# A change to a kernel

A Trainium2 kernel in raw Bass. Each change is traced through the code before it is run; then its result is given, and at the end why.

## The inputs

The reference program's inputs, by name, type and shape:

~~~text
x: float32 [32, 512, 64, 64]
L0_conv_conv1_w: float32 [128, 512]
L0_conv_bn1_g: float32 [128]
L0_conv_bn1_b: float32 [128]
L0_conv_bn1_m: float32 [128]
L0_conv_bn1_v: float32 [128]
L0_conv_q_w: float32 [64, 128]
L0_conv_bnq_g: float32 [64]
L0_conv_bnq_b: float32 [64]
L0_conv_bnq_m: float32 [64]
L0_conv_bnq_v: float32 [64]
L0_conv_k_w: float32 [16, 128]
L0_conv_v_w: float32 [32, 128]
L0_conv_bnv_g: float32 [32]
L0_conv_bnv_b: float32 [32]
L0_conv_bnv_m: float32 [32]
L0_conv_bnv_v: float32 [32]
L0_conv_emb: float32 [16, 15, 15]
L0_conv_bn2_g: float32 [128]
L0_conv_bn2_b: float32 [128]
L0_conv_bn2_m: float32 [128]
L0_conv_bn2_v: float32 [128]
L0_conv_conv3_w: float32 [512, 128]
L0_conv_bn3_g: float32 [512]
L0_conv_bn3_b: float32 [512]
L0_conv_bn3_m: float32 [512]
L0_conv_bn3_v: float32 [512]
~~~

## The kernel

This version passes the check below. Parts that the changes do not touch are left out, as marked.

~~~python
from contextlib import ExitStack
import concourse.bass as bass
from concourse import mybir
F32 = mybir.dt.float32
BF16 = mybir.dt.bfloat16
ALU = mybir.AluOpType
ACT = mybir.ActivationFunctionType
AX_X = mybir.AxisListType.X
P = 128
EPS = 1e-5
# ... lines 11 to 37 stand in the diff
def lambda_block(nc, x, w1, bn1, wq, bnq, wk, wv, bnv, emb, bn2, w3, bn3, out):
    B, C, H, W = x.shape
    N = H * W
    CT = C // P
    MID = w1.shape[0]
    QC = wq.shape[0]
    DK = wk.shape[0]
    DV = wv.shape[0]
    HEADS = QC // DK
    KV = DV + DK
    NCH = N // CHUNK
    HALF = 512
    NBY, NXB = H // BY, W // BX
    XQ = 2
# ... lines 52 to 66 stand in the diff
    with ctx:
        def sb(name, shape, dt=F32):
            return ctx.enter_context(nc.sbuf_tensor(name, shape, dt))
# ... lines 70 to 80 stand in the diff
        w1T = sb("w1T", [P, CT, MID])
        w1e = sb("w1e", [P, CT, MID])
        w3T = sb("w3T", [P, CT, P])
        wqT = sb("wqT", [P, QC])
# ... lines 85 to 92 stand in the diff
        par = sb("par", [P, 4, 8])
        psc = sb("psc", [P, 8])
        pbi = sb("pbi", [P, 8])
        g8 = sb("g8", [P, 4, 8])
        gmean = sb("gmean", [P, CT])
        gtmp = sb("gtmp", [P, CT])
        gve = sb("gve", [P, CT])
        gvar = sb("gvar", [P, CT])
        gsq = sb("gsq", [P, CT])
# ... lines 102 to 119 stand in the diff
        wqr = region[0:QC, o:o + MID]; o += MID
        wkvr = region[0:KV, o:o + MID]; o += MID
        vbb = region[0:DV, o:o + P]; o += P
        NE = len(SPLIT) * DK
        RR = R * R
        emb6 = region[0:NE, o:o + RR]; o += RR
# ... lines 126 to 128 left out
        dlt = region[0:NE, o:o + DK]; o += DK
        Esel = region[0:NE, o:o + 128].bitcast(BF16)[:, 0:RR]; o += 128
        ring = [ctx.enter_context(nc.psum_tensor(f"ring{i}", [P, CHUNK], F32)) for i in range(3)]
        acc = [ctx.enter_context(nc.psum_tensor(f"acc{i}", [P, HALF], F32)) for i in range(2)]
# ... lines 133 to 141 left out
        ring_full = [sem(f"ring_full{i}") for i in range(3)]
        x_in = [sem(f"x_in{j}") for j in range(NCH)]
        res_in = [sem(f"res_in{j}") for j in range(NCH)]
# ... lines 145 to 151 stand in the diff
        nb1_ready = sem("nb1_ready")
        h1_ready = sem("h1_ready")
        qh_ready = sem("qh_ready")
        r1_ready = sem("r1_ready")
        qm_done = sem("qm_done")
        qparts_ready = sem("qparts_ready")
        q_in = sem("q_in")
        vs_ready = sem("vs_ready")
        vx_ready = sem("vx_ready")
        kmax_done = sem("kmax_done")
        kexp_done = sem("kexp_done")
# ... lines 163 to 177 stand in the diff
        LAM_END = lambda_order(False)
        OUT = [f"o{j}.{t}" for j in range(NCH) for t in range(CT)]
        FIRST = len(GN_USES) + len(FRONT)
        PER = len(LAM) + len(FRONT) + len(OUT)
        assert PER % 3 == 0
        class Uses:
# ... lines 184 to 187 left out
            def slot(self, name):
                return (self.start + self.at[name]) % 3
            def full(self, name):
                return self.it * (PER // 3) + (self.start + self.at[name]) // 3 + 1
            def before(self, name):
                n = self.at[name] - 3
                return self.order[n] if n >= 0 else None
        def moved(name, b):
            if name == "cl":
                return cl_ready, b + 1
            if name in GN_USES:
# ... lines 199 to 211 stand in the diff
        def uses_before_loop():
            return Uses(images(GN_USES + FRONT, 0), 0, 0)
        def uses_in_loop(b):
            order = [(name, b + 1 if name in GN_USES else b) for name in LAM]
            return Uses(order + images(FRONT, b + 1) + images(OUT, b), FIRST, b)
        def uses_after_loop():
            return Uses(images(LAM_END + OUT, B - 1), FIRST, B - 1)
        block = ctx.enter_context(nc.Block())
        @block.sync
# ... lines 221 to 263 stand in the diff
                sp.dma_start(X[:, j, :, :], xv[b, :, :, j * CHUNK:(j + 1) * CHUNK]).then_inc(res_in[j], 16)
            for j in range(NCH):
                sp.sem_inc(out_done[j], HEAD)
                load_x(0, j)
            sp.dma_start(w1r, w1).then_inc(setup_in, 16)
            sp.dma_start(w3r, w3.rearrange("(t p) c -> p t c", p=P)).then_inc(setup_in, 16)
            sp.dma_start(wqr, wq).then_inc(setup_in, 16)
            sp.dma_start(wkvr[0:DV, :], wv).then_inc(setup_in, 16)
            sp.dma_start(wkvr[DV:KV, :], wk).then_inc(setup_in, 16)
            for g in range(len(SPLIT)):
                sp.dma_start(emb6[g * DK:(g + 1) * DK, :], emb.rearrange("k a b -> k (a b)")).then_inc(setup_in, 16)
            sp.wait_ge(setup_pool, 1)
            for n, (bn, size) in enumerate([(bn1, MID), (bn2, P), (bnq, QC), (bnv, DV)]):
                for a in range(4):
                    sp.dma_start(par[0:size, a, n:n + 1],
                                 bn[a].rearrange("(p a) -> p a", a=1)).then_inc(setup_in, 16)
            for a in range(4):
                for t in range(CT):
                    sp.dma_start(par[:, a, 4 + t:5 + t],
                                 bn3[a][t * P:(t + 1) * P].rearrange("(p a) -> p a", a=1)).then_inc(setup_in, 16)
# ... lines 284 to 299 stand in the diff
            for j in range(NCH):
                sp.wait_ge(out_done[j], e * (16 * CT) + HEAD)
                reload(e, j)
            during_output(e)
            for j in range(NCH):
                sp.wait_ge(out_done[j], B * 16 * CT + HEAD)
        N_SETUP_IN = 16 * (5 + len(SPLIT) + 16 + 4 * CT)
        @block.tensor
        def _(pe):
            def take(u, name):
                s = u.slot(name)
                prior = u.before(name)
                if prior:
                    pe.wait_ge(*moved(*prior))
                return ring[s], ring_full[s]
            def gn_product(u, b, name):
                if name == "gmean":
                    pe.wait_ge(stats_ready, b * 2 + 1)
                    dst, full = take(u, name)
                    nc.tensor.matmul(dst[:, 0:CT], grp[:, :], mv[:, :, 0], start=True, stop=True).then_inc(full, 1)
                elif name == "gvar":
                    pe.wait_ge(stats_ready, b * 2 + 2)
                    dst, full = take(u, name)
                    nc.tensor.matmul(dst[:, 0:CT], grp[:, :], gve[:, :], start=True, stop=True).then_inc(full, 1)
                else:
# ... lines 325 to 329 left out
                    last.then_inc(full, 1)
            def front(u, b):
                for name in FRONT:
                    kind, j = name[0], int(name[1])
                    if kind == "c":
# ... lines 335 to 337 left out
                        dst, full = take(u, name)
                        for hh in range(CHUNK // HALF):
                            for c in range(CT):
                                last = nc.tensor.matmul(dst[:, hh * HALF:(hh + 1) * HALF], w1e[:, c, :],
                                                        X[:, j, c, hh * HALF:(hh + 1) * HALF],
                                                        start=(c == 0), stop=(c == CT - 1))
                        last.then_inc(full, 1)
                    elif kind == "q":
                        pe.wait_ge(h1_ready, b * NCH + j + 1)
                        dst, full = take(u, name)
                        for hh in range(CHUNK // HALF):
                            last = nc.tensor.matmul(dst[0:QC, hh * HALF:(hh + 1) * HALF], wqT[:, :],
                                                    h1[:, j % 2, hh * HALF:(hh + 1) * HALF], start=True, stop=True)
                        last.then_inc(full, 1)
                    else:
                        dst, full = take(u, name)
                        for i in range(CHUNK // P):
# ... lines 355 to 419 stand in the diff
                        for hh in range(CHUNK // HALF):
                            n0 = j * CHUNK + hh * HALF
                            last = nc.tensor.matmul(dst[:, hh * HALF:(hh + 1) * HALF], w3T[:, t, :],
                                                    h2[:, n0:n0 + HALF], start=True, stop=True)
                        last.then_inc(full, 1)
# ... lines 425 to 434 left out
            nc.tensor.matmul(ring[1][:, P:P + DV], vbb, ident[0:DV, 0:DV], start=True, stop=True).then_inc(setup_pe, 1)
# ... lines 436 to 439 left out
            with pe.Fori(0, B - 1) as b:
                u = uses_in_loop(b)
                lam(u, b, True)
                front(u, b + 1)
                output(u, b)
# ... lines 445 to 454 stand in the diff
            def full(u, name):
                act.wait_ge(ring_full[u.slot(name)], u.full(name))
                return ring[u.slot(name)]
# ... lines 458 to 460 left out
            def front(u, b):
                for name in FRONT:
                    kind, j = name[0], int(name[1])
                    if kind == "c":
                        if j == 0:
                            act.wait_ge(nb1_ready, b + 1)
                        if j >= 2:
                            act.wait_ge(ring_full[u.slot(f"k{j - 2}")], u.full(f"k{j - 2}"))
                        src = full(u, name)
                        nc.scalar.activation(h1[:, j % 2, :], src[:, :], ACT.Relu, bias=nb1[:, 0:1])\
# ... lines 471 to 523 stand in the diff
                def __init__(self, base):
                    self.base, self.n = base, 0
                def __call__(self, ins):
# ... lines 527 to 529 left out
            def full(u, name):
                dve.wait_ge(ring_full[u.slot(name)], u.full(name))
                return ring[u.slot(name)]
            def stats_part(b, n):
# ... lines 534 to 536 left out
                for c in range(CT):
                    last = nc.vector.bn_stats(st[:, c, n, :], X[:, j, c, hh * HALF:(hh + 1) * HALF])
# ... lines 539 to 550 left out
            def gn_mean(chain, u, b):
                src = full(u, "gmean")
                nc.vector.tensor_copy(gmean[:, :], src[:, 0:CT]).then_inc(gmean_ready, 1)
# ... lines 554 to 556 left out
                nc.vector.tensor_tensor(gve[:, :], gtmp[:, :], mv[:, :, 1], ALU.add).then_inc(stats_ready, 1)
            def gn_var(chain, u, b):
                src = full(u, "gvar")
                nc.vector.tensor_scalar(gvar[:, :], src[:, 0:CT], EPS, None, ALU.add).then_inc(gvar_ready, 1)
# ... lines 561 to 563 left out
                for c in range(CT):
                    last = nc.vector.tensor_scalar(w1e[:, c, :], w1T[:, c, :], rstd[:, c:c + 1], None, ALU.mult)
                last.then_inc(w1e_ready, 1)
                chain(nc.vector.tensor_tensor(gtmp[:, :], gmean[:, :], rstd[:, :], ALU.mult))
                chain(nc.vector.tensor_tensor(bnew[:, :], pbi[:, 4:8], gtmp[:, :], ALU.subtract))
            def gn_bias(u, b):
# ... lines 570 to 576 stand in the diff
                    kind, j = name[0], int(name[1])
# ... lines 578 to 586 stand in the diff
                        n = CHUNK // P
                        kv = src[:, 0:n * KV].rearrange("p (n c) -> p n c", c=KV)
                        last = nc.vector.tensor_copy(kS[:, j * n:(j + 1) * n, :], kv[:, :, DV:KV])
                        if j == NCH - 1:
                            chain(last)
# ... lines 592 to 601 stand in the diff
                nc.vector.tensor_tensor(kS[:, :, :], kS[:, :, :],
                                        kst[:, :].unsqueeze(2).to_broadcast([P, PT, DK]),
# ... lines 604 to 622 stand in the diff
                        if n == len(STAT_STEPS) - 1:
                            gn_aggregate(chain, b + 1, last)
                    if with_stats:
                        if GN_AFTER.get(i) == "gmean":
                            gn_mean(chain, u, b + 1)
                        if GN_AFTER.get(i) == "gvar":
# ... lines 629 to 651 stand in the diff
            g, be, m, v = (par[:, a, :] for a in range(4))
            nc.vector.tensor_scalar(v, v, EPS, None, ALU.add).then_inc(setup_dve, 1)
            dve.wait_ge(setup_act, 1)
            chain(nc.vector.reciprocal(g8[:, 0, :], psc[:, :]))
# ... lines 656 to 664 left out
            nc.vector.tensor_copy(vbb, pbi[0:DV, 3:4].to_broadcast([DV, P])).then_inc(setup_scaled, 1)
# ... lines 666 to 669 left out
            nc.vector.tensor_tensor(epart[2], eres, epart[1], ALU.subtract).then_inc(setup_parts, 2)
            dve.wait_ge(setup_pe, 1)
            nc.vector.tensor_copy(w1T[:, :, :].rearrange("p c n -> p (c n)"), ring[0][:, 0:HALF])
            nc.vector.tensor_copy(w3T[:, :, :].rearrange("p c n -> p (c n)"), ring[0][:, HALF:2 * HALF])
            nc.vector.tensor_copy(wqT[:, :], ring[1][:, 0:QC])
# ... lines 675 to 688 stand in the diff
            gn_aggregate(chain, 0, last)
            gn_mean(chain, u, 0)
            gn_var(chain, u, 0)
# ... lines 692 to 711 stand in the diff
            nc.gpsimd.memset(ident[:, :], 0.0).then_inc(setup_pool, 1)
            pool.wait_ge(setup_pool, 2)
            nc.gpsimd.affine_select(out=ident[:, :], in_=ident[:, :], compare_op=ALU.not_equal, fill=1.0, base=0,
                                    pattern=[[-1, P]], channel_multiplier=1).then_inc(setup_pool, 1)
            nc.gpsimd.memset(dlt, 0.0).then_inc(setup_gp, 1)
            n = 1
            for g in range(NPART):
                pool.wait_ge(setup_gp, n)
                nc.gpsimd.affine_select(out=dlt, in_=dlt, compare_op=ALU.not_equal, fill=1.0, base=-g * DK,
                                        pattern=[[-1, DK]], channel_multiplier=1).then_inc(setup_gp, 1)
# ... lines 722 to 727 left out
                                    pattern=[[-CPG, P // CPG], [0, CPG]], channel_multiplier=1).then_inc(setup_gp, 1)
            n += 1
# ... lines 730 to 744 stand in the diff
def kernel(**inputs):
    import numpy as np
# ... lines 747 to 750 left out
    for name in _IN:
        a = np.ascontiguousarray(inputs[name])
        arrays[name + "_dram"] = a
        ap[name.replace("L0_conv_", "")] = nc.dram_tensor(name + "_dram", a.shape, mybir.dt.from_np(a.dtype),
                                                          kind="ExternalInput").ap()
# ... lines 756 to 761 left out
~~~

## The check

Each version is built for the chip and then run in the instruction-level simulator with its race detector on. The run must end, and the outputs must be finite and agree with the reference within bounds. A version can fail by a data race, a semaphore race, a deadlock, NaN or inf, wrong values, a read of memory that it has not written, or a refusal by the build. The simulator fills memory that was never written with NaN and refuses most reads of bytes that still belong to an earlier tile.

## Change 1, to the kernel above

~~~diff
--- before.py
+++ after.py
@@ -11,27 +11,30 @@
 GROUPS = 32
 R = 15
 PAD = (R - 1) // 2
-BY, BX = 4, 8
+BY, BX = 8, 8
 PIX = BY * BX
-WX = BX + R - 1
-TD = 5
+WY, WX = BY + R - 1, BX + R - 1
+WIN = WY * WX
 NT = 4
-KWIN = TD * WX
-LASTD = BY + R - 1 - (NT - 1) * TD
+LASTW = WIN - (NT - 1) * P
 NPART = 3
 SPLIT = [(0, 0), (1, 0), (2, 0), (0, 1), (1, 1), (0, 2)]
 CHUNK = 1024
 STAT_STEPS = [2, 4, 5, 6, 8, 9, 10, 12]
 GN_AFTER = {13: "gmean", 14: "gvar", 15: "bias1"}
-VECTOR_YO = 1
-WGEN_AT = [0, 6, 12, 18]
+ROWS = 2
+PARTS = BY // ROWS
+POOL_TILES = [1, 3, 5, 7, 9, 11, 13]
+SOFTMAX_AFTER = (1, 5)
+VECTOR_PART = 1
+WGEN_AT = [0, 3, 6, 9]
 def front_order():
     return ["c0", "c1", "q0", "k0", "c2", "q1", "k1", "c3", "q2", "k2", "q3", "k3"]
 def lambda_order(with_stats):
-    order = ["cl"] + [f"w0.{yo}" for yo in range(BY)]
+    order = ["cl"] + [f"w0.{part}" for part in range(PARTS)]
     for i in range(16):
         if i < 15:
-            order += [f"w{i + 1}.{yo}" for yo in range(BY)]
+            order += [f"w{i + 1}.{part}" for part in range(PARTS)]
         if with_stats and i in GN_AFTER:
             order.append(GN_AFTER[i])
     return order
@@ -52,15 +55,14 @@
     NQ = NXB // XQ
     NBLK = NBY * XQ
     UNITS = NQ * NT
-    assert MID == P and HEADS * DV == P and HEADS * PIX == P and NCH == 4 and CT == 4 and NQ == 4
-    VROWS = (NBY - 1) * BY + (NT - 1) * TD + 1
-    XROWS = VROWS + TD - 1
+    assert MID == P and HEADS * DV == P and DV == 32 and NCH == 4 and CT == 4 and NQ == 4
+    XM = (H + 2 * PAD + BY - 1) // BY
+    WPAD = W + 2 * PAD
     PT = N // P
     CPG = C // GROUPS
-    KC = KWIN + DK
-    EROWS = NT * TD + BY
-    EOFF = BY * WX
-    SLOTS = 4
+    KC = LASTW + DK
+    ECOLS = WX + BX
+    EOFF = BX * WY
     xv = x.rearrange("b (c p) h w -> b p c (h w)", p=P)
     ov = out.rearrange("b (c p) h w -> b p c (h w)", p=P)
     ctx = ExitStack()
@@ -70,11 +72,12 @@
         def sem(name):
             return ctx.enter_context(nc.semaphore(name))
         X = sb("X", [P, NCH, CT, CHUNK])
-        region = sb("region", [P, 2 * NBLK * P])
+        region = sb("region", [P, 2 * NBLK * HEADS * PIX])
         Q = sb("Q", [len(SPLIT) * DK, HEADS, N], BF16)
         h2 = sb("h2", [P, N])
-        V = sb("V", [P, SLOTS, VROWS * DV])
-        vX = sb("vX", [P, XROWS, DV])
+        V = sb("V", [P, NT, NXB, NBY * DV])
+        vX = sb("vX", [W, BY, XM, DV])
+        vD = nc.dram_tensor("v_windows", (WPAD, WY, NBY * DV), F32, kind="Internal").ap()
         vS = sb("vS", [P, PT, DV])
         kS = sb("kS", [P, PT, DK])
         T = sb("T", [P, CHUNK])
@@ -85,8 +88,9 @@
         wkvT = sb("wkvT", [P, KV])
         grp = sb("grp", [P, P])
         ident = sb("ident", [P, P])
-        Epad = sb("Epad", [len(SPLIT) * DK, EROWS * WX], BF16)
-        Elast = sb("Elast", [len(SPLIT) * DK, PIX, KC], BF16)
+        qD = nc.dram_tensor("q_parts", (QC, NPART, N), BF16, kind="Internal").ap()
+        Epad = sb("Epad", [len(SPLIT) * DK, ECOLS * WY], BF16)
+        Elast = sb("Elast", [len(SPLIT) * DK, PIX, P], BF16)
         vbias = sb("vbias", [P, DV])
         st = sb("st", [P, CT, 2 * NCH, 6])
         mv = sb("mv", [P, CT, 2])
@@ -102,18 +106,19 @@
         rstd = sb("rstd", [P, CT])
         bnew = sb("bnew", [P, CT])
         rcur = sb("rcur", [P, CT])
+        r1cur = sb("r1cur", [P, CT])
         bcur = sb("bcur", [P, CT])
         nb1 = sb("nb1", [P, 1])
         kst = sb("kst", [P, PT])
         clS = sb("clS", [DK, DV])
-        Wt = region[:, :].rearrange("p (u b n) -> p u b n", u=2, n=P)
+        Wt = region[:, :].rearrange("p (u b n) -> p u b n", u=2, n=HEADS * PIX)
         h1 = region[:, 0:2 * CHUNK].rearrange("p (u n) -> p u n", u=2)
-        qp = region[0:QC, 2 * CHUNK:2 * CHUNK + NPART * N // 2].bitcast(BF16).rearrange(
-            "p (a n) -> p a n", a=NPART)
-        r1 = T[0:QC, :]
-        Qv = Q[:, :, :].rearrange("p h (yb yo x) -> p h yb yo x", yo=BY, x=W)
+        q0 = region[0:QC, 2 * CHUNK:2 * CHUNK + N // 2].bitcast(BF16)
+        q12 = region[QC:2 * QC, 2 * CHUNK:2 * CHUNK + N].bitcast(BF16).rearrange("p (a n) -> p a n", a=2)
+        r1 = region[QC:2 * QC, 2 * CHUNK + N:4 * CHUNK + N].rearrange("p (u n) -> p u n", u=2)
+        Qv = Q[:, :, :].rearrange("p h (yb yo xb xo) -> p h xb yb yo xo", yo=BY, xb=NXB, xo=BX)
         h2v = h2[:, :].rearrange("p (y x) -> p y x", x=W)
-        Vv = V[:, :, :].rearrange("p s (y v) -> p s y v", v=DV)
+        Vv = V[:, :, :, :].rearrange("p t xb (yb v) -> p t xb yb v", v=DV)
         o = 0
         w1r = region[:, o:o + C]; o += C
         w3r = region[:, o:o + CT * P].rearrange("p (t n) -> p t n", t=CT); o += CT * P
@@ -145,7 +150,8 @@
         out_done = [sem(f"out_done{j}") for j in range(NCH)]
         stats_ready = sem("stats_ready")
         gmean_ready = sem("gmean_ready")
-        sum_ready = sem("sum_ready")
+        whole_sum = sem("whole_sum")
+        half_sum = sem("half_sum")
         gvar_ready = sem("gvar_ready")
         sqrt_done = sem("sqrt_done")
         w1e_ready = sem("w1e_ready")
@@ -163,15 +169,23 @@
         soft_ready = sem("soft_ready")
         cl_ready = sem("cl_ready")
         content_in = sem("content_in")
-        v_in = [sem(f"v_in{s}") for s in range(SLOTS)]
+        q_out = sem("q_out")
+        v_out = sem("v_out")
+        v_in = sem("v_in")
+        setup_vd = sem("setup_vd")
+        setup_zero = sem("setup_zero")
+        half_relu = sem("half_relu")
+        pool_out = sem("pool_out")
         w_by_act = sem("w_by_act")
         w_by_dve = sem("w_by_dve")
         half_done = sem("half_done")
-        t_ready = sem("t_ready")
         h2_ready = sem("h2_ready")
         out_ready = sem("out_ready")
         dve_link = sem("dve_link")
         HEAD = 1
+        N_VOUT = -(-WY // BY)
+        VEC_TILES = [n for n in range(NCH * CT) if n not in POOL_TILES]
+        NPOOL, NVEC = len(POOL_TILES), len(VEC_TILES)
         GN_USES = ["gmean", "gvar", "bias1"]
         FRONT = front_order()
         LAM = lambda_order(True)
@@ -199,13 +213,17 @@
                 return {"gmean": gmean_ready, "gvar": gvar_ready, "bias1": nb1_ready}[name], b + 1
             kind = name[0]
             if kind == "w":
-                i, yo = (int(a) for a in name[1:].split("."))
-                if yo == VECTOR_YO:
+                i, part = (int(a) for a in name[1:].split("."))
+                if part == VECTOR_PART:
                     return w_by_dve, b * UNITS + i + 1
-                return w_by_act, b * ((BY - 1) * UNITS) + (BY - 1) * i + (yo if yo < VECTOR_YO else yo - 1) + 1
+                before = part if part < VECTOR_PART else part - 1
+                return w_by_act, b * ((PARTS - 1) * UNITS) + (PARTS - 1) * i + before + 1
             if kind == "o":
                 j, t = (int(a) for a in name[1:].split("."))
-                return sum_ready, b * (NCH * CT) + HEAD + j * CT + t + 1
+                n = j * CT + t
+                if n in POOL_TILES:
+                    return half_sum, b * NPOOL + HEAD + POOL_TILES.index(n) + 1
+                return whole_sum, b * NVEC + HEAD + VEC_TILES.index(n) + 1
             return {"c": h1_ready, "q": r1_ready, "k": vs_ready}[kind], b * NCH + int(name[1]) + 1
         def images(order, b):
             return [(name, b) for name in order]
@@ -221,43 +239,44 @@
         def _(sp):
             def load_x(b, j):
                 sp.dma_start(X[:, j, :, :], xv[b, :, :, j * CHUNK:(j + 1) * CHUNK]).then_inc(x_in[j], 16)
-            def load_windows(xb):
-                s = xb % SLOTS
-                x0 = xb * BX - PAD
-                left = max(0, -x0)
-                for d in range(TD):
-                    if left:
-                        sp.dma_start(Vv[d * WX:d * WX + left, s, :, :],
-                                     vX[W:W + left, d:d + VROWS, :]).then_inc(v_in[s], 16)
-                    sp.dma_start(Vv[d * WX + left:(d + 1) * WX, s, :, :],
-                                 vX[x0 + left:x0 + WX, d:d + VROWS, :]).then_inc(v_in[s], 16)
-            def spread_q(b):
-                sp.wait_ge(qparts_ready, b * NCH + NCH)
+            def store_q(b, j):
+                sp.wait_ge(qparts_ready, b * NCH + j + 1)
+                cols = slice(j * CHUNK, (j + 1) * CHUNK)
+                sp.dma_start(qD[:, 0, cols], q0[:, cols]).then_inc(q_out, 16)
+                sp.dma_start(qD[:, 1:NPART, cols], q12[:, :, cols]).then_inc(q_out, 16)
+            def spread(b):
+                sp.wait_ge(vx_ready, b * BY + BY)
+                for a in range(0, WY, BY):
+                    n = min(BY, WY - a)
+                    sp.dma_start(vD[PAD:PAD + W, a:a + n, :],
+                                 vX[:, 0:n, a // BY:a // BY + NBY, :].rearrange("x r m v -> x r (m v)"))\
+                        .then_inc(v_out, 16)
+                sp.wait_ge(q_out, b * (32 * NCH) + 32 * NCH)
                 for g, (a, _e) in enumerate(SPLIT):
-                    for h in range(HEADS):
-                        sp.dma_start(Q[g * DK:(g + 1) * DK, h, :],
-                                     qp[h * DK:(h + 1) * DK, a, :]).then_inc(q_in, 16)
-            def first_windows(b):
-                sp.wait_ge(vx_ready, b * (2 * NCH) + 2 * NCH)
-                for xb in range(SLOTS):
-                    load_windows(xb)
+                    sp.dma_start(Q[g * DK:(g + 1) * DK, :, :],
+                                 qD[:, a, :].rearrange("(h k) n -> k h n", k=DK)).then_inc(q_in, 16)
+                sp.wait_ge(v_out, b * (16 * N_VOUT) + 16 * N_VOUT)
+                row = NBY * DV
+                for t in range(NT):
+                    n = P if t < NT - 1 else LASTW
+                    src = bass.AP(vD.tensor, t * P * row, [[row, n], [BX * WY * row, NXB], [1, row]])
+                    sp.dma_start(V[0:n, t, :, :], src).then_inc(v_in, 16)
             def during_lambda(b, last):
                 sp.wait_ge(cl_ready, b + 1)
-                for s in range(SLOTS):
-                    sp.dma_start(Vv[KWIN:KC, s, (NT - 1) * TD:VROWS:BY, :],
-                                 clS[:, :].unsqueeze(1).to_broadcast([DK, NBY, DV])).then_inc(content_in, 16)
+                sp.dma_start(V[LASTW:KC, NT - 1, :, :].rearrange("k xb (yb v) -> k (xb yb) v", v=DV),
+                             clS[:, :].unsqueeze(1).to_broadcast([DK, NXB * NBY, DV])).then_inc(content_in, 16)
                 if not last:
                     for j in range(NCH):
                         sp.wait_ge(out_done[j], b * (16 * CT) + HEAD)
                         load_x(b + 1, j)
-                for q in range(NQ - SLOTS // XQ):
-                    sp.wait_ge(half_done, b * (2 * UNITS) + 2 * NT * (q + 1))
-                    for xb in range(SLOTS + XQ * q, SLOTS + XQ * (q + 1)):
-                        load_windows(xb)
             def during_output(b):
                 for j in range(NCH):
                     for t in range(CT):
-                        sp.wait_ge(out_ready, b * (NCH * CT) + j * CT + t + 1)
+                        n = j * CT + t
+                        if n in POOL_TILES:
+                            sp.wait_ge(pool_out, b * NPOOL + HEAD + POOL_TILES.index(n) + 1)
+                        else:
+                            sp.wait_ge(out_ready, b * NVEC + VEC_TILES.index(n) + 1)
                         sp.dma_start(ov[b, :, t, j * CHUNK:(j + 1) * CHUNK],
                                      X[:, j, t, :]).then_inc(out_done[j], 16)
             def reload(b, j):
@@ -284,16 +303,27 @@
             sp.wait_ge(setup_parts, 3)
             for g, (_a, e) in enumerate(SPLIT):
                 sp.dma_start(Esel[g * DK:(g + 1) * DK, :], epart[e][g * DK:(g + 1) * DK, :]).then_inc(setup_edma, 16)
-            spread_q(0)
-            first_windows(0)
+            sp.wait_ge(setup_zero, 1)
+            for x0 in (0, PAD + W):
+                for a in range(0, WY, BY):
+                    n = min(BY, WY - a)
+                    sp.dma_start(vD[x0:x0 + PAD, a:a + n, :],
+                                 vX[0:PAD, 0:n, 0:NBY, :].rearrange("x r m v -> x r (m v)")).then_inc(setup_vd, 16)
+            sp.wait_ge(setup_vd, 2 * N_VOUT * 16)
+            for j in range(NCH):
+                store_q(0, j)
+            spread(0)
             with sp.Fori(0, B - 1) as b:
                 u = uses_in_loop(b)
                 during_lambda(b, False)
-                for j in range(NCH):
-                    sp.wait_ge(ring_full[u.slot(f"c{j}")], u.full(f"c{j}"))
-                    reload(b, j)
-                spread_q(b + 1)
-                first_windows(b + 1)
+                for name in FRONT:
+                    j = int(name[1])
+                    if name[0] == "c":
+                        sp.wait_ge(ring_full[u.slot(name)], u.full(name))
+                        reload(b, j)
+                    if name[0] == "k":
+                        store_q(b + 1, j)
+                spread(b + 1)
                 during_output(b)
             e = B - 1
             during_lambda(e, True)
@@ -355,65 +385,61 @@
                             last = nc.tensor.matmul(dst[:, i * KV:(i + 1) * KV], h1[:, j % 2, i * P:(i + 1) * P],
                                                     wkvT[:, :], start=True, stop=True)
                         last.then_inc(full, 1)
-            def weights(u, i, yo):
+            def weights(u, i, part):
                 q, t = divmod(i, NT)
-                dst, full = take(u, f"w{i}.{yo}")
-                for xo in range(BX):
+                dst, full = take(u, f"w{i}.{part}")
+                n = HEADS * NBLK
+                for k in range(ROWS * BX):
+                    yo, xo = part * ROWS + k // BX, k % BX
                     if t < NT - 1:
-                        m = KWIN
-                        e0 = EOFF + (t * TD - yo) * WX - xo
-                        lhsT = Epad[:, e0:e0 + KWIN]
+                        e0 = EOFF + t * P - xo * WY - yo
+                        lhsT = Epad[:, e0:e0 + P]
                     else:
-                        m = KC
                         lhsT = Elast[:, yo * BX + xo, :]
-                    x0 = q * XQ * BX + xo
-                    last = nc.tensor.matmul(dst[0:m, xo * P:(xo + 1) * P], lhsT,
-                                            Qv[:, :, :, yo, x0:x0 + BX + 1:BX],
-                                            start=(xo % 4 == 0), stop=True, skip_group_check=True)
+                    last = nc.tensor.matmul(dst[:, k * n:(k + 1) * n], lhsT,
+                                            Qv[:, :, XQ * q:XQ * (q + 1), :, yo, xo],
+                                            start=(k * n % HALF == 0), stop=True, skip_group_check=True)
                 last.then_inc(full, 1)
             def lam(u, b, with_stats):
                 pe.wait_ge(*moved(f"q{NCH - 1}", b))
                 pe.wait_ge(*moved(f"k{NCH - 1}", b))
-                pe.wait_ge(sum_ready, b * (NCH * CT) + HEAD)
+                pe.wait_ge(half_sum, b * NPOOL + HEAD)
                 pe.wait_ge(soft_ready, b + 1)
                 dst, full = take(u, "cl")
                 for i in range(PT):
                     last = nc.tensor.matmul(dst[0:DK, 0:DV], kS[:, i, :], vS[:, i, :],
                                             start=(i == 0), stop=(i == PT - 1))
                 last.then_inc(full, 1)
-                pe.wait_ge(q_in, b * (16 * len(SPLIT) * HEADS) + 16 * len(SPLIT) * HEADS)
-                for yo in range(BY):
-                    weights(u, 0, yo)
+                pe.wait_ge(whole_sum, b * NVEC + HEAD)
+                pe.wait_ge(q_in, b * (16 * len(SPLIT)) + 16 * len(SPLIT))
+                pe.wait_ge(v_in, b * (16 * NT) + 16 * NT)
+                for part in range(PARTS):
+                    weights(u, 0, part)
                 for i in range(UNITS):
                     q, t = divmod(i, NT)
-                    k = KWIN if t < NT - 1 else KC
-                    pe.wait_ge(w_by_act, b * ((BY - 1) * UNITS) + (BY - 1) * (i + 1))
+                    k = P if t < NT - 1 else KC
+                    pe.wait_ge(w_by_act, b * ((PARTS - 1) * UNITS) + (PARTS - 1) * (i + 1))
                     pe.wait_ge(w_by_dve, b * UNITS + i + 1)
-                    if t == 0:
-                        for xb in range(XQ * q, XQ * (q + 1)):
-                            s = xb % SLOTS
-                            per = 16 * (2 * TD + (TD if s == 0 else 0))
-                            first = 16 * (TD + (TD if s == 0 else 0))
-                            pe.wait_ge(v_in[s], b * per + (first if xb < SLOTS else per))
                     if i == NT - 1:
-                        pe.wait_ge(content_in, b * (16 * SLOTS) + 16 * SLOTS)
+                        pe.wait_ge(content_in, b * 16 + 16)
                     for blk in range(NBLK):
                         if i < UNITS - 1 and blk in WGEN_AT:
                             weights(u, i + 1, WGEN_AT.index(blk))
-                        bank, pos = divmod(blk, NBLK // 2)
-                        if t == 0 and pos == 0:
-                            pe.wait_ge(t_ready, b * (2 * NQ) + HEAD + max(2 * q - 1 + bank, 0))
-                        yb, xbi = divmod(blk, XQ)
-                        last = nc.tensor.matmul(acc[bank][:, pos * DV:(pos + 1) * DV], Wt[0:k, i % 2, blk, :],
-                                                Vv[0:k, (XQ * q + xbi) % SLOTS, yb * BY + t * TD, :],
-                                                start=(t == 0 and pos == 0), stop=(t == NT - 1),
-                                                skip_group_check=True)
-                        if pos == NBLK // 2 - 1:
+                        xbi, yb = divmod(blk, NBY)
+                        if t == 0 and yb == 0:
+                            pe.wait_ge(h2_ready, b * NXB + HEAD + max(XQ * (q - 1) + xbi + 1, 0))
+                        for h in range(HEADS):
+                            last = nc.tensor.matmul(acc[xbi][h * DV:(h + 1) * DV, yb * PIX:(yb + 1) * PIX],
+                                                    Vv[0:k, t, XQ * q + xbi, yb, :],
+                                                    Wt[0:k, i % 2, blk, h * PIX:(h + 1) * PIX],
+                                                    start=(t == 0 and yb == 0), stop=(t == NT - 1),
+                                                    skip_group_check=True)
+                        if yb == NBY - 1:
                             last.then_inc(half_done, 1)
                     if with_stats and i in GN_AFTER:
                         gn_product(u, b + 1, GN_AFTER[i])
             def output(u, b):
-                pe.wait_ge(h2_ready, b * (XQ * NQ) + HEAD + XQ * NQ)
+                pe.wait_ge(h2_ready, b * NXB + HEAD + NXB)
                 for j in range(NCH):
                     for t in range(CT):
                         dst, full = take(u, f"o{j}.{t}")
@@ -445,10 +471,11 @@
             u = uses_after_loop()
             lam(u, B - 1, False)
             output(u, B - 1)
-        def move_weights(engine_copy, u, i, yo):
-            m = KWIN if i % NT < NT - 1 else KC
-            src = ring[u.slot(f"w{i}.{yo}")][0:m, :].rearrange("m (xo h b) -> m h b xo", xo=BX, h=HEADS)
-            dst = Wt[0:m, i % 2, :, :].rearrange("m b (h yo xo) -> m h b yo xo", h=HEADS, yo=BY)[:, :, :, yo, :]
+        def move_weights(engine_copy, u, i, part):
+            m = P if i % NT < NT - 1 else KC
+            n = ROWS * BX
+            src = ring[u.slot(f"w{i}.{part}")][0:m, :].rearrange("m (k h b) -> m h b k", k=n, h=HEADS)
+            dst = Wt[0:m, i % 2, :, :].rearrange("m b (h y k) -> m h b y k", h=HEADS, k=n)[:, :, :, part, :]
             return engine_copy(dst, src)
         @block.scalar
         def _(act):
@@ -471,53 +498,65 @@
                             .then_inc(h1_ready, 1)
                     elif kind == "q":
                         src = full(u, name)
-                        nc.scalar.activation(qp[:, 0, j * CHUNK:(j + 1) * CHUNK], src[0:QC, :], ACT.Identity,
+                        nc.scalar.activation(q0[:, j * CHUNK:(j + 1) * CHUNK], src[0:QC, :], ACT.Identity,
                                              bias=pbi[0:QC, 2:3]).then_inc(qh_ready, 1)
                     else:
-                        act.wait_ge(vs_ready, b * NCH + j + 1)
-                        n = CHUNK // P
-                        r0 = PAD + j * (CHUNK // W)
-                        for odd in range(2):
-                            nc.scalar.copy(vX[0:W, r0 + odd:r0 + odd + 2 * n - 1:2, :],
-                                           vS[W * odd:W * (odd + 1), j * n:(j + 1) * n, :]).then_inc(vx_ready, 1)
                         act.wait_ge(r1_ready, b * NCH + j + 1)
-                        nc.scalar.copy(qp[:, 1, j * CHUNK:(j + 1) * CHUNK], r1).then_inc(qm_done, 1)
+                        nc.scalar.copy(q12[:, 0, j * CHUNK:(j + 1) * CHUNK], r1[:, j % 2, :]).then_inc(qm_done, 1)
+                act.wait_ge(vs_ready, b * NCH + NCH)
+                for r in range(BY):
+                    m0 = 0 if r >= PAD else 1
+                    y0 = m0 * BY + r - PAD
+                    odd = y0 % 2
+                    nc.scalar.copy(vX[:, r, m0:m0 + NBY, :],
+                                   vS[W * odd:W * (odd + 1), y0 // 2:PT:BY // 2, :]).then_inc(vx_ready, 1)
+            def softmax_exp(b):
                 act.wait_ge(kmax_done, b + 1)
                 nc.scalar.activation(kS[:, :, :], kS[:, :, :], ACT.Exp).then_inc(kexp_done, 1)
             def lam(u, b, with_stats):
                 src = full(u, "cl")
                 nc.scalar.copy(clS[:, :], src[0:DK, 0:DV]).then_inc(cl_ready, 1)
+                act.wait_ge(pool_out, b * NPOOL + HEAD)
                 def move(i):
-                    for yo in range(BY):
-                        if yo != VECTOR_YO:
-                            full(u, f"w{i}.{yo}")
-                            move_weights(nc.scalar.copy, u, i, yo).then_inc(w_by_act, 1)
+                    for part in range(PARTS):
+                        if part != VECTOR_PART:
+                            full(u, f"w{i}.{part}")
+                            move_weights(nc.scalar.copy, u, i, part).then_inc(w_by_act, 1)
                 move(0)
                 for i in range(UNITS):
                     if i < UNITS - 1:
                         move(i + 1)
                     q, t = divmod(i, NT)
                     if t == NT - 1:
-                        act.wait_ge(t_ready, b * (2 * NQ) + HEAD + 2 * (q + 1))
-                        Tv = T[:, :].rearrange("p (yb xb yo xo) -> p xb yb yo xo", xb=XQ, yo=BY, xo=BX)
                         for xbi in range(XQ):
+                            act.wait_ge(half_done, b * (XQ * UNITS) + XQ * i + xbi + 1)
                             x0 = (q * XQ + xbi) * BX
-                            nc.scalar.activation(
-                                h2v[:, :, x0:x0 + BX].rearrange("p (yb yo) xo -> p yb yo xo", yo=BY),
-                                Tv[:, xbi], ACT.Relu,
-                                bias=pbi[:, 1:2], scale=psc[:, 1:2]).then_inc(h2_ready, 1)
+                            nc.scalar.activation(h2v[:, :, x0:x0 + BX],
+                                                 acc[xbi][:, :].rearrange("p (y x) -> p y x", x=BX), ACT.Relu,
+                                                 bias=pbi[:, 1:2], scale=psc[:, 1:2]).then_inc(h2_ready, 1)
                     if with_stats and GN_AFTER.get(i) == "gvar":
                         sqrt_of_var(b + 1)
+            def output(b, softmax):
+                for i, n in enumerate(POOL_TILES):
+                    act.wait_ge(half_sum, b * NPOOL + HEAD + i + 1)
+                    nc.scalar.activation(h1[:, i % 2, :], h1[:, i % 2, :], ACT.Relu,
+                                         bias=bcur[:, n % CT:n % CT + 1]).then_inc(half_relu, 1)
+                    if softmax and n == SOFTMAX_AFTER[0]:
+                        softmax_exp(b + 1)
             act.sem_inc(h2_ready, HEAD)
             act.wait_ge(setup_dve, 1)
             nc.scalar.activation(psc[:, :], par[:, 3, :], ACT.Sqrt).then_inc(setup_act, 1)
             sqrt_of_var(0)
+            act.wait_ge(setup_vd, 2 * N_VOUT * 16)
             front(uses_before_loop(), 0)
+            softmax_exp(0)
             with act.Fori(0, B - 1) as b:
                 u = uses_in_loop(b)
                 lam(u, b, True)
                 front(u, b + 1)
+                output(b, True)
             lam(uses_after_loop(), B - 1, False)
+            output(B - 1, False)
         @block.vector
         def _(dve):
             class Chain:
@@ -570,7 +609,8 @@
                 src = full(u, "bias1")
                 nc.vector.tensor_tensor(nb1[:, :], pbi[:, 0:1], src[:, 0:1], ALU.subtract).then_inc(nb1_ready, 1)
             def keep_for_output(chain):
-                chain(nc.vector.tensor_scalar(rcur[:, :], rstd[:, :], 1.0, None, ALU.add))
+                chain(nc.vector.tensor_copy(rcur[:, :], rstd[:, :]))
+                chain(nc.vector.tensor_scalar(r1cur[:, :], rstd[:, :], 1.0, None, ALU.add))
                 chain(nc.vector.tensor_copy(bcur[:, :], bnew[:, :]))
             def front(chain, u, b):
                 for name in FRONT:
@@ -578,9 +618,10 @@
                     if kind == "q":
                         src = full(u, name)
                         dve.wait_ge(qh_ready, b * NCH + j + 1)
-                        dve.wait_ge(qparts_ready, b * NCH + j)
-                        nc.vector.scalar_tensor_tensor(r1, src[0:QC, :], pbi[0:QC, 2:3],
-                                                       qp[:, 0, j * CHUNK:(j + 1) * CHUNK],
+                        if j >= 2:
+                            dve.wait_ge(qparts_ready, b * NCH + j - 1)
+                        nc.vector.scalar_tensor_tensor(r1[:, j % 2, :], src[0:QC, :], pbi[0:QC, 2:3],
+                                                       q0[:, j * CHUNK:(j + 1) * CHUNK],
                                                        ALU.add, ALU.subtract).then_inc(r1_ready, 1)
                     elif kind == "k":
                         src = full(u, name)
@@ -592,10 +633,12 @@
                         nc.vector.tensor_tensor(vS[:, j * n:(j + 1) * n, :], kv[:, :, 0:DV],
                                                 vbias[:, :].unsqueeze(1).to_broadcast([P, n, DV]),
                                                 ALU.add).then_inc(vs_ready, 1)
+            def softmax_max(chain):
                 chain(nc.vector.reduce_max(kst[:, :], kS[:, :, :], AX_X))
                 nc.vector.tensor_tensor(kS[:, :, :], kS[:, :, :],
                                         kst[:, :].unsqueeze(2).to_broadcast([P, PT, DK]),
                                         ALU.subtract).then_inc(kmax_done, 1)
+            def softmax_sum(chain, b):
                 dve.wait_ge(kexp_done, b + 1)
                 chain(nc.vector.reduce_sum(kst[:, :], kS[:, :, :], AX_X))
                 chain(nc.vector.reciprocal(kst[:, :], kst[:, :]))
@@ -604,19 +647,13 @@
                                         ALU.mult).then_inc(soft_ready, 1)
             def lam(chain, u, b, with_stats):
                 def move(i):
-                    full(u, f"w{i}.{VECTOR_YO}")
-                    move_weights(nc.vector.tensor_copy, u, i, VECTOR_YO).then_inc(w_by_dve, 1)
+                    full(u, f"w{i}.{VECTOR_PART}")
+                    move_weights(nc.vector.tensor_copy, u, i, VECTOR_PART).then_inc(w_by_dve, 1)
+                dve.wait_ge(pool_out, b * NPOOL + HEAD)
                 move(0)
                 for i in range(UNITS):
                     if i < UNITS - 1:
                         move(i + 1)
-                    q, t = divmod(i, NT)
-                    if t == NT - 1:
-                        dve.wait_ge(h2_ready, b * (XQ * NQ) + HEAD + XQ * q)
-                        for bank in range(2):
-                            dve.wait_ge(half_done, b * (2 * UNITS) + 2 * i + bank + 1)
-                            nc.vector.transpose(T[:, bank * HALF:(bank + 1) * HALF], acc[bank][:, :])\
-                                .then_inc(t_ready, 1)
                     if with_stats and i in STAT_STEPS:
                         n = STAT_STEPS.index(i)
                         last = stats_part(b + 1, n)
@@ -629,23 +666,37 @@
                             gn_var(chain, u, b + 1)
                         if GN_AFTER.get(i) == "bias1":
                             gn_bias(u, b + 1)
-            def output(u, b, split):
-                dve.wait_ge(qparts_ready, split * NCH)
-                for j in range(NCH):
-                    dve.wait_ge(res_in[j], b * 16 + 16)
-                    for t in range(CT):
-                        src = full(u, f"o{j}.{t}")
-                        nc.vector.scalar_tensor_tensor(T[:, :], X[:, j, t, :], rcur[:, t:t + 1], src[:, :],
-                                                       ALU.mult, ALU.add).then_inc(sum_ready, 1)
-                        dve.wait_ge(sum_ready, b * (NCH * CT) + HEAD + j * CT + t + 1)
+            def output(chain, u, b, softmax):
+                for n in range(NCH * CT):
+                    j, t = divmod(n, CT)
+                    if t == 0:
+                        dve.wait_ge(res_in[j], b * 16 + 16)
+                    src = full(u, f"o{j}.{t}")
+                    if n in POOL_TILES:
+                        i = POOL_TILES.index(n)
+                        if i >= 2:
+                            dve.wait_ge(pool_out, b * NPOOL + HEAD + i - 1)
+                        nc.vector.scalar_tensor_tensor(h1[:, i % 2, :], X[:, j, t, :], rcur[:, t:t + 1],
+                                                       src[:, :], ALU.mult, ALU.add).then_inc(half_sum, 1)
+                    else:
+                        i = VEC_TILES.index(n)
+                        if i:
+                            dve.wait_ge(out_ready, b * NVEC + i)
+                        nc.vector.scalar_tensor_tensor(T[:, :], X[:, j, t, :], r1cur[:, t:t + 1], src[:, :],
+                                                       ALU.mult, ALU.add).then_inc(whole_sum, 1)
+                        dve.wait_ge(whole_sum, b * NVEC + HEAD + i + 1)
                         nc.vector.scalar_tensor_tensor(X[:, j, t, :], T[:, :], bcur[:, t:t + 1], X[:, j, t, :],
                                                        ALU.add, ALU.max).then_inc(out_ready, 1)
-                        dve.wait_ge(out_ready, b * (NCH * CT) + j * CT + t + 1)
+                    if softmax and n == SOFTMAX_AFTER[0]:
+                        softmax_max(chain)
+                    if softmax and n == SOFTMAX_AFTER[1]:
+                        softmax_sum(chain, b + 1)
+                dve.wait_ge(out_ready, b * NVEC + NVEC)
+                dve.wait_ge(half_relu, b * NPOOL + NPOOL)
+            dve.sem_inc(whole_sum, HEAD)
+            dve.sem_inc(half_sum, HEAD)
             chain = Chain(0)
-            dve.sem_inc(t_ready, HEAD)
-            dve.sem_inc(sum_ready, HEAD)
-            nc.vector.memset(vX[:, :, :], 0.0)
-            nc.vector.memset(V[:, :, :], 0.0)
+            nc.vector.memset(vX[:, :, :, :], 0.0).then_inc(setup_zero, 1)
             chain(nc.vector.memset(Epad[:, :], 0.0))
             chain(nc.vector.memset(Elast[:, :, :], 0.0))
             dve.wait_ge(setup_in, N_SETUP_IN)
@@ -675,14 +726,14 @@
             nc.vector.tensor_copy(wkvT[:, :], ring[1][:, QC:QC + KV])
             chain(nc.vector.tensor_copy(vbias[:, :], ring[1][:, P:P + DV]))
             dve.wait_ge(setup_edma, 16 * len(SPLIT))
-            chain(nc.vector.tensor_copy(Epad[:, EOFF:EOFF + R * WX].rearrange("p (a b) -> p a b", b=WX)[:, :, 0:R],
-                                        Esel.rearrange("p (a b) -> p a b", a=R)))
+            chain(nc.vector.tensor_copy(Epad[:, EOFF:EOFF + R * WY].rearrange("p (b a) -> p b a", a=WY)[:, :, 0:R],
+                                        Esel.rearrange("p (a b) -> p b a", a=R)))
             dve.wait_ge(setup_pool, 4)
             for yo in range(BY):
                 for xo in range(BX):
-                    e0 = EOFF + ((NT - 1) * TD - yo) * WX - xo
-                    nc.vector.tensor_copy(Elast[:, yo * BX + xo, 0:LASTD * WX], Epad[:, e0:e0 + LASTD * WX])
-            chain(nc.vector.tensor_copy(Elast[:, :, KWIN:KC], dlt.unsqueeze(1).to_broadcast([NE, PIX, DK])))
+                    e0 = EOFF + (NT - 1) * P - xo * WY - yo
+                    nc.vector.tensor_copy(Elast[:, yo * BX + xo, 0:LASTW], Epad[:, e0:e0 + LASTW])
+            chain(nc.vector.tensor_copy(Elast[:, :, LASTW:KC], dlt.unsqueeze(1).to_broadcast([NE, PIX, DK])))
             u = uses_before_loop()
             for n in range(8):
                 last = stats_part(0, n)
@@ -692,20 +743,22 @@
             gn_bias(u, 0)
             keep_for_output(chain)
             front(chain, u, 0)
+            softmax_max(chain)
+            softmax_sum(chain, 0)
             pre = chain.n
-            LOOP_LINKS = 16
+            LOOP_LINKS = 17
             with dve.Fori(0, B - 1) as b:
                 chain = Chain(b * LOOP_LINKS + pre)
                 u = uses_in_loop(b)
                 lam(chain, u, b, True)
                 front(chain, u, b + 1)
-                output(u, b, b + 2)
+                output(chain, u, b, True)
                 keep_for_output(chain)
                 assert chain.n == LOOP_LINKS, chain.n
             chain = Chain((B - 1) * LOOP_LINKS + pre)
             u = uses_after_loop()
             lam(chain, u, B - 1, False)
-            output(u, B - 1, B)
+            output(chain, u, B - 1, False)
         @block.gpsimd
         def _(pool):
             nc.gpsimd.memset(par[:, :, :], 1.0).then_inc(setup_pool, 1)
@@ -730,15 +783,26 @@
             pool.wait_ge(setup_gp, n)
             nc.gpsimd.affine_select(out=gv, in_=gv, compare_op=ALU.is_ge, fill=0.0, base=CPG - 1,
                                     pattern=[[CPG, P // CPG], [0, CPG]], channel_multiplier=-1).then_inc(setup_pool, 1)
-            def split_q(b):
+            def split_q(b, outputs):
+                pool.wait_ge(pool_out, outputs * NPOOL + HEAD)
                 for j in range(NCH):
                     cols = slice(j * CHUNK, (j + 1) * CHUNK)
                     pool.wait_ge(qm_done, b * NCH + j + 1)
-                    nc.gpsimd.tensor_tensor(qp[:, 2, cols], r1, qp[:, 1, cols], ALU.subtract)\
+                    nc.gpsimd.tensor_tensor(q12[:, 1, cols], r1[:, j % 2, :], q12[:, 0, cols], ALU.subtract)\
                         .then_inc(qparts_ready, 1)
-            split_q(0)
+            def output(b, splits):
+                pool.wait_ge(qparts_ready, splits * NCH)
+                for i, n in enumerate(POOL_TILES):
+                    j, t = divmod(n, CT)
+                    pool.wait_ge(half_relu, b * NPOOL + i + 1)
+                    nc.gpsimd.tensor_tensor(X[:, j, t, :], X[:, j, t, :], h1[:, i % 2, :], ALU.add)\
+                        .then_inc(pool_out, 1)
+            pool.sem_inc(pool_out, HEAD)
+            split_q(0, 0)
             with pool.Fori(0, B - 1) as b:
-                split_q(b + 1)
+                split_q(b + 1, b)
+                output(b, b + 2)
+            output(B - 1, B)
 _IN = ["x"] + ["L0_conv_" + n for n in (
     "conv1_w bn1_g bn1_b bn1_m bn1_v q_w bnq_g bnq_b bnq_m bnq_v k_w v_w bnv_g bnv_b bnv_m bnv_v emb "
     "bn2_g bn2_b bn2_m bn2_v conv3_w bn3_g bn3_b bn3_m bn3_v").split()]
~~~

### Trace

1. Hunks in order.
- Constants: blocks become 8x8, the window 22x22 = 484 in four tiles (`LASTW` = 100), weights in 4 parts, `POOL_TILES` added.
- Allocation: `V`, `vX`, `Epad`, `Elast` resized; DRAM `vD`, `qD` added; `q0`, `q12`, `r1` placed in `region`; `r1cur` added.
- Semaphores: `whole_sum`, `half_sum`, `q_out`, `v_out`, `v_in`, `setup_vd`, `setup_zero`, `half_relu`, `pool_out`; `sum_ready`, `t_ready` removed.
- `moved`: new counts.
- SP: `store_q`, `spread`, one content DMA, zero margins of `vD`.
- PE: `weights`, column-tiled `acc` products.
- ACT: `q12`, eight `vX` copies, direct `h2`, relu of Pool tiles, later exp.
- DVE: split softmax, no transposes, two output paths, `LOOP_LINKS` 17.
- Pool: `split_q` on two slots, `output`.

2. Space. With DK = 16: X 65536, region 32768, Q 32768, h2 16384, V 32768, vX 10240, vS 4096, kS 2048, T 4096, three weight tiles 6144, wqT and wkvT 448, grp and ident 1024, Epad 30·22·2 = 1320, Elast 64·128·2 = 16384, remaining small tiles 1668. The sum is 227692 against 229376 (224 KiB), before padding of a few small tiles. It exceeds the roughly 208 KiB that the Trainium skill's SBUF page gives as usable after the scratch. The old version summed to about 225200, also above that figure, and built, so the bound in force here is above about 225200. PSUM is unchanged: three 4 KiB rings and two 2 KiB banks.

3. Window indexing. Does the flat AP leave `vD`? The last row is 3·128+99+7·176 = 1715, and 78·22−1 = 1715. Are all rows written? x 0–6 and 71–77 come from the zero margins, 7–70 from `spread`; a runs 0, 8, 16 with n = 8, 8, 6. The highest m is 2+8 = 10 = `XM`. For r = 0 the copies start at m0 = 1, y0 = 1 (odd half, pairs 0, 4, …, 28); r = 6 gives y0 = 7; r = 7 gives m0 = 0, y0 = 0. Each moves 8 rows, and the rest of `vX` stays zero from the memset that increments `setup_zero`. Every byte has a writer.

4. Embedding indexing. `e0 = EOFF + t * P - xo * WY - yo`: the minimum is 176−154−7 = 15, the maximum end for t = 2 is 560, and `Elast` ends at 660 = 30·22. A negative dy−yo falls on positions 15–21 of the previous column, which are zero. The fill maps b to x and a to y, matching w = dx·22+dy. `Elast` columns 116–127 are zero from its memset, so M = 128 reads written bytes. These agree.

5. Weight layout. k runs 0–15 with n = 64, so dst reaches 1024; `start` falls at k = 0 and 8, one per bank. The column order is (h, xb, yb), and blk = xbi·8+yb matches `divmod(blk, NBY)`. In `Wt` the column is h·64 + part·16 + k, and (2·part + k//8)·8 + k%8 = part·16+k. For the last tile only 116 rows move and K = 116 is read; V rows 100–115 come from the content DMA, awaited at i = 3.

6. Accumulation. Four heads write partitions 0, 32, 64, 96 of one bank, each with `start` at t = 0, yb = 0. Does one head's start erase another's bits? The Trainium skill's PSUM page limits the clear to the bank and the written quadrants; each head owns one quadrant. Later yb columns find clear bits and overwrite, then add for t = 1–3. The single `last.then_inc(half_done, 1)` is enough, since the skill's TensorE page says matmuls complete in program order. Before reuse, q = 1, bank 0 waits HEAD+1, bank 1 HEAD+2. ACT reads `acc` only after `half_done`.

7. Ring. PER = 68+12+16 = 96, divisible by 3. The first three LAM uses have no prior: `cl` follows tile 13 (Pool; `half_sum` waited), w0.0 and w0.1 follow tiles 14 and 15 (`whole_sum` waited before `weights`). For b = 0 they follow k2, q3, k3, covered by `moved` of q3 and k3. Deadlock around unit 4? ACT runs move(4), then both h2 copies for unit 3, then move(5). PE at blk 8 waits for the second h2 after generating only w5.0–w5.2, which need w4.1–w4.3 moved. No cycle.

8. The aliases in `region`. h1 is columns 0–2047; q0 2048–4095 on partitions 0–63; q12 2048–6143 and r1 6144–8191 on 64–127. Can `Wt` overwrite q parts still being stored? PE waits `q_in` before w0.0, SP waits `q_out` 128 per image before those DMAs, and `store_q` follows `qparts_ready`; the chain closes. r1 slot j%2 is refilled at j = 2 after `qparts_ready` b·4+1, when Pool has finished slot 0, and Pool had itself waited for ACT's read through `qm_done`.

9. h1 as output buffer. Does DVE overwrite h1 while k3 reads it? DVE's front has consumed k3's `ring_full`; in the last image, the first output product follows every `Wt` read on PE. Slot i%2 waits `pool_out` HEAD+i−1, so tile i−2 is finished. In the next image both ACT and DVE wait `pool_out` b·7+1 before the first `Wt` move. The chain holds.

10. Cross-image DMA. `spread(b+1)` overwrites V and Q: it waits `vx_ready`, which ACT increments after the last `half_done`. New `vX` writes follow the old `v_out`, via PE's `v_in` wait. `qD` is rewritten after `qparts_ready`, which follows PE's `q_in`. At setup ACT waits `setup_vd` before touching `vX`.

11. Softmax and output. DVE does max after tile 1, ACT exp after its first relu, DVE sum after tile 5, whose slot needs only Pool's first tile; ACT does relu 0 before exp, so nothing circles. Links gain one (`keep_for_output` has three), 16 to 17. Arithmetic: max(x(1+r)+y+b, x) equals x+relu(xr+y+b). `bcur` is rewritten only after `half_relu` reaches 7 per image. SP stores tile n after the matching `pool_out` or `out_ready`; 7+9 = 16.

12. Operands. ACT copies PSUM to SBUF, and Pool touches only SBUF. The r1 instruction has both SBUF inputs on partition 0 and its output on 64; the VectorE quadrant rule concerns inputs.

13. Forecast: no fault was found. The riskiest new access is h1 reused inside `region` for output tiles, closed by `act.wait_ge(pool_out, b * NPOOL + HEAD)` and DVE's equal wait. Residual risk lies in the tight SBUF total and the column-tiled products' builder checks.

Verdict before the run: it passes the check (chance of passing: 80 in 100).

### Result

The version passed the check.

## Why change 1 passed

A near version failed with a data race:

~~~text
RaceCondition: Serialization hazard (Pool instruction with Q7 core 0 reading SBUF partitions 64-79 then Pool instruction with Q7 core 4 reading SBUF partitions 64-79): the earlier instruction is Pool instruction #23 and engine Pool is only synchronized with Pool instructions through #21 when the current instruction issues; two Q7 cores both reading, or both writing, the same 16 SBUF partitions at the same time can corrupt data and hang the Pool engine (seen on trn2 hardware). Make the Pool engine wait for the earlier instruction's completion before it issues the current one.
Earlier instruction:
[cut]
~~~

From that version to this one (the hunks that bear on the fault; 6 others are left out):

~~~diff
--- before.py
+++ after.py
@@ -780,5 +784,6 @@
             nc.gpsimd.affine_select(out=gv, in_=gv, compare_op=ALU.is_ge, fill=0.0, base=CPG - 1,
                                     pattern=[[CPG, P // CPG], [0, CPG]], channel_multiplier=-1).then_inc(setup_pool, 1)
-            def split_q(b):
+            def split_q(b, outputs):
+                pool.wait_ge(pool_out, outputs * NPOOL + HEAD)
                 for j in range(NCH):
                     cols = slice(j * CHUNK, (j + 1) * CHUNK)
@@ -786,5 +791,6 @@
                     nc.gpsimd.tensor_tensor(q12[:, 1, cols], r1[:, j % 2, :], q12[:, 0, cols], ALU.subtract)\
                         .then_inc(qparts_ready, 1)
-            def output(b):
+            def output(b, splits):
+                pool.wait_ge(qparts_ready, splits * NCH)
                 for i, n in enumerate(POOL_TILES):
                     j, t = divmod(n, CT)
@@ -793,9 +799,9 @@
                         .then_inc(pool_out, 1)
             pool.sem_inc(pool_out, HEAD)
-            split_q(0)
+            split_q(0, 0)
             with pool.Fori(0, B - 1) as b:
-                split_q(b + 1)
-                output(b)
-            output(B - 1)
+                split_q(b + 1, b)
+                output(b, b + 2)
+            output(B - 1, B)
 _IN = ["x"] + ["L0_conv_" + n for n in (
     "conv1_w bn1_g bn1_b bn1_m bn1_v q_w bnq_g bnq_b bnq_m bnq_v k_w v_w bnv_g bnv_b bnv_m bnv_v emb "
~~~

The easiest place to break is Pool's queue. `split_q` works at start partition 64 (`r1` and `q12` are `region[QC:2 * QC, ...]`), while `output` reads `X` and `h1` from partition 0. Cores are counted from the operand's start, so partitions 64-79 belong to core 0 in the first and core 4 in the second. The rule that decides comes from the message: Pool must wait for the earlier instruction's completion before the second core reads them.

`pool.wait_ge(qparts_ready, splits * NCH)` in `output` is that wait; `output(b, b + 2)` and `output(B - 1, B)` cover every split issued so far. `split_q` waits `pool_out` for the opposite order.

The near version called `output(b)` without it. Its message, core 0 then core 4, fits a `split_q` instruction followed by one of `output`. Pool being synchronized only through #21 with #23 pending likely reflects DVE's `dve.wait_ge(qparts_ready, b * NCH + j - 1)`: that reaches `output` through `half_sum` and `half_relu` and covers only the first two of four splits. The kernel before the change gave Pool no output tiles, so only `split_q`, at partition 0, ran in the loop.

The trace in hindsight. The forecast was right, but the trace never examined the risk the near run exposed. Step 9 tied h1's slots to `pool_out`, and step 12 wrote only that "Pool touches only SBUF"; neither compared the start partitions of Pool's two kinds of instruction, 64 and 0, nor named the new waits inside `split_q` and `output`. Step 7 did close the ring slots reused by `cl`, w0.0 and w0.1 through `half_sum` and `whole_sum`. The run settles step 2's doubt about space and step 13's about builder checks, for the build and simulator only; on a chip, not run.

To carry over. When a change puts new work on Pool beside instructions that start at another partition, compare the start partitions and find a Pool wait on the earlier instruction's completion wherever different Q7 cores read the same 16 partitions.
